# A change to a kernel

A Trainium2 kernel in raw Bass. Each change is traced through the code before it is run; then its result is given, and at the end why.

## The inputs

From the reference program:

~~~python
kernel_name = 'mk_macaron_d1_jaxref_r8_c7bf56'
~~~

The reference program's inputs, by name, type and shape:

~~~text
L0_attn_x: float32 [16, 512, 128]
L0_attn_in_proj_w: float32 [644, 128]
L0_attn_out_proj_w: float32 [128, 256]
L0_attn_A_log: float32 [4]
L0_attn_dt_bias: float32 [4]
L0_attn_Dparam: float32 [4]
L0_attn_ln_w: float32 [256]
L0_attn_ln_b: float32 [256]
L0_attn_ni_w: float32 [128]
L0_attn_ni_b: float32 [128]
L0_attn_no_w: float32 [128]
L0_attn_no_b: float32 [128]
L0_ffn_W_A: float32 [8, 64, 128]
L0_ffn_W_B: float32 [8, 256, 64]
L0_ffn_W_up: float32 [8, 256, 128]
L0_ffn_W_down: float32 [8, 128, 256]
~~~

## The kernel

This version passes the check below. Parts that the changes do not touch are left out, as marked.

~~~python
import numpy as np
import concourse.bass as bass
from concourse import mybir
from contextlib import ExitStack
F32 = mybir.dt.float32
BF16 = mybir.dt.bfloat16
I32 = mybir.dt.int32
U32 = mybir.dt.uint32
ALU = mybir.AluOpType
ACT = mybir.ActivationFunctionType
AX = mybir.AxisListType
P = 128
BATCH, SEQ, D = 16, 512, 128
TOK = BATCH * SEQ
TILES = TOK // P
SQ = 2
CHUNKS = SEQ // P
GT = SQ * CHUNKS
GROUPS = TILES // GT
SLOTS = 4
E, K2, R, F = 8, 2, 64, 256
INNER, STATE, HEADS, HD = 256, 64, 4, 64
# ... lines 23 to 28 stand in the diff
C_DT, C_BC = NZX, NZX + HEADS
NDB = HEADS + STATE
# ... lines 31 to 41 left out
LOG_CAP = float(np.log(0.99))
C_ID, C_TRI, C_STRICT, C_LAST = 0, P, 2 * P, 3 * P
C_IOTA = 4 * P
# ... lines 45 to 51 stand in the diff
        self.eng, self.sem, self.n = eng, sem, 0
    def __call__(self, ins):
        self.n += 1
        return ins.then_inc(self.sem, 1)
    def sync(self, upto=None):
        self.eng.wait_ge(self.sem, upto or self.n)
    def restart(self):
        self.sync()
        self.eng.sem_clear(self.sem)
        self.n = 0
def macaron(nc, x, consts, wA_T, wA, wB_T, wUp_T, wDn_T, in_T, out_T, vecs, dt_bias, A_log, Dparam,
            no_w, no_b, out, debug=None):
    ctx = ExitStack()
    with ctx:
        def sb(name, shape, dt=F32):
            return ctx.enter_context(nc.sbuf_tensor(name, shape, dt))
        def ps(name, shape=(P, 512), dt=F32):
# ... lines 69 to 76 stand in the diff
        WAT = sb("WAT", [P, E * R])
        work = sb("work", [P, 3, GT, INNER])
# ... lines 79 to 82 left out
        WIN = sb("WIN", [P, NZX + HEADS + 2 * STATE])
        WOUT = sb("WOUT", [P, 2, D])
        ident, tri = cst[:, C_ID:C_ID + P], cst[:, C_TRI:C_TRI + P]
        lastrow = cst[:, C_LAST:C_LAST + P]
        strict_bf = sb("strict_bf", [P, P], BF16)
        tri_bf = sb("tri_bf", [P, P], BF16)
# ... lines 89 to 95 stand in the diff
        Dh = sb("Dh", [P, HEADS])
# ... lines 97 to 106 stand in the diff
        sq = G_sq[:, 1:3].rearrange("p q (j a) d -> p q j (a d)", j=E // 2)
        ss, sc = sb("ss", [P, GT, E]), sb("sc", [P, GT, E])
        nt1, nt2 = sb("nt1", [P, GT * E]), sb("nt2", [P, GT * E])
        mx, mi = sb("mx", [P, GT, 8]), sb("mi", [P, GT, 8], U32)
        mif = sb("mif", [P, GT, K2])
# ... lines 112 to 125 stand in the diff
        yT = GW[:, :, :].rearrange("p k (t j) -> p k t j", j=P)
        row_f, exp_f = sb("row_f", [P, ETILES]), sb("exp_f", [P, ETILES])
# ... lines 128 to 130 left out
        ex = wide[:, E * (F + D):]
        def ex_part(at, *shape):
# ... lines 133 to 142 stand in the diff
        BTs, CTs = sb("BTs", [STATE, GT, P]), sb("CTs", [STATE, GT, P])
        Bt, Binf = sb("Bt", [P, GT, STATE]), sb("Binf", [P, GT])
# ... lines 145 to 148 left out
        S = sb("S", [STATE, SQ, 2, INNER])
        kmax, bnd = sb("kmax", [P, SQ, HEADS]), sb("bnd", [P, GT, HEADS])
        ok_state, ok_decay = sb("ok_state", [P, GT, HEADS]), sb("ok_decay", [P, GT, HEADS])
        state_u = sb("state_u", [P, 2, 2, STATE])
        state, step_u = state_u[:, 0], state_u[:, 1]
# ... lines 154 to 160 stand in the diff
        v, pe, act, pool, sp = nc.vector, nc.tensor, nc.scalar, nc.gpsimd, nc.sync
        loaded, loaded_first = sem("loaded"), sem("loaded_first")
# ... lines 163 to 170 stand in the diff
            eng.wait_ge(semaphore, value)
            eng.sem_inc(passed, 1)
# ... lines 173 to 193 left out
        def norm_stats(ch, name, srcs, scale=1.0, eps=EPS, order=range(GT), before={}):
# ... lines 195 to 208 left out
        def normalise(name, t, dst, src):
            _, rstd, shift = norms[name]
            return act.activation(dst, src, ACT.Identity, scale=rstd[:, t:t + 1], bias=shift[:, t:t + 1])
        def tiles_of(arr, g):
            return [arr[:, bass.ds((g * GT + t) * D, D)] for t in range(GT)]
        def route_sems(n, slots, T, gate, scores):
            names = ("norm_ready", "rows_ready", "rowsT_made", "rowsT_ready", "gate_made", "squared", "summed",
                     "chosen", "ranked", "diff_ready", "diff_exp", "placed")
            sems = {k: sem(f"gate{n}_{k}") for k in names}
            sems["n"] = min(n, 2) - 1
# ... lines 219 to 224 stand in the diff
            norm_stats(ch, "rows", srcs)
            v.sem_inc(r["norm_ready"], 1)
        def route_choose(ch, r, g, q):
# ... lines 228 to 230 left out
            else:
# ... lines 232 to 236 left out
                v.sem_inc(r["summed"], 1)
# ... lines 238 to 246 left out
            v.tensor_tensor(ediff[:, :], mx[:, :, 1], mx[:, :, 0], ALU.subtract).then_inc(r["diff_ready"], 1)
# ... lines 248 to 253 left out
            v.tensor_tensor(OH_[:, bass.ds(g * (GT * K2 * E), GT * K2 * E)].rearrange("p (n e) -> p n e", e=E), iota,
                            mif[:, :, :].rearrange("p t c -> p (t c)").unsqueeze(2).broadcast_to([P, GT * K2, E]),
                            ALU.is_equal).then_inc(r["chosen"], 1)
        def route_place(ch, r, g, q, turn):
            ranks = B[1]
            v.wait_ge(r["diff_exp"], g + 1)
            ch(v.tensor_scalar(den[:, :], eexp[:, :], 2.0, 2.0, ALU.mult, ALU.add))
# ... lines 261 to 269 stand in the diff
            ch.sync()
            ch(v.tensor_tensor(base[:, :], ranks[:, GT * E:(GT + 1) * E], base[:, :], ALU.add))
            for c in range(K2):
                oh = OH_[:, bass.ds(g * (GT * K2 * E), GT * K2 * E)].rearrange("p (t c e) -> p t c e", c=K2, e=E)
# ... lines 274 to 291 stand in the diff
            half, j = divmod(k, E // 2)
            if k == 0:
                pe.wait_ge(r["rowsT_ready"], g * 2 + 2)
# ... lines 295 to 297 left out
        def route_pe_gate_by_token(r, g, t):
            pe.wait_ge(r["rowsT_ready"], g * 2 + (t // 4 + 1))
# ... lines 300 to 302 left out
        def route_pe_scores(r, g, q, half):
            pe.wait_ge(r["squared"], g * E + (half + 1) * (E // 2))
            for t in range(half * 4, (half + 1) * 4):
                for j in range(E // 2):
                    last = pe.matmul(B[r["scores"][q]][:, t * E:(t + 1) * E], sq[:, half, j, (t % 4) * P:(t % 4 + 1) * P],
                                     cst[:, C_BLK + j * E:C_BLK + (j + 1) * E], start=j == 0, stop=j == E // 2 - 1)
            if half == 1:
                last.then_inc(r["summed"], 1)
# ... lines 311 to 316 left out
        def route_pe_rank(r, g):
# ... lines 318 to 323 left out
            for before in range(1, GT + 1):
                for c in range(K2):
                    last = pe.matmul(B[1][:, before * E:(GT + 1) * E], ones_bf[:, :], oh[:, 0:GT + 1 - before, c, :],
                                     start=False, stop=before == GT and c == K2 - 1)
            last.then_inc(r["ranked"], 1)
        def route_act_rows(r, g, q, turn, srcs, tiles=range(GT)):
            if tiles[0] == 0:
# ... lines 331 to 337 stand in the diff
                act.wait_ge(r["rowsT_made"], g * 2 + (half + 1))
                act.activation(xT[:, half * 4 * P:(half + 1) * 4 * P], B[r["T"][half]][:, :], ACT.Copy)\
                    .then_inc(r["rowsT_ready"], 1)
# ... lines 341 to 346 left out
        def route_act_exp(r, g):
            act.wait_ge(r["diff_ready"], g + 1)
            act.activation(eexp[:, :], ediff[:, :], ACT.Exp).then_inc(r["diff_exp"], 1)
        def route_pool(r, n, g, q):
            wait_on(pool, r["placed"], g + 1)
            for t in range(GT):
                for c in range(K2):
# ... lines 354 to 360 stand in the diff
            ch.sync()
            v.sem_inc(zidx_ready, 1)
            ch(v.tensor_scalar(cnt_i[:, :], cnt[:, :], float(P - 1), None, ALU.add))
            ch.sync()
            ch(v.tensor_scalar(cnt_i[:, :], cnt_i[:, :], 7, None, ALU.arith_shift_right))
            ch.sync()
            ch(v.tensor_copy(ntl[:, :], cnt_i[:, :]))
            ch.sync()
            ch(v.tensor_copy(tend[:, 0:1], ntl[:, 0:1]))
            ch.sync()
# ... lines 371 to 380 stand in the diff
            ch(v.tensor_tensor(below[:, :, :], row_f[:, :].unsqueeze(2).broadcast_to([P, ETILES, E]),
                               tend[:, :].unsqueeze(1).broadcast_to([P, ETILES, E]), ALU.is_ge))
            ch.sync()
            ch(v.tensor_reduce(exp_f[:, :], below[:, :, :], AX.X, ALU.add))
            ch.sync()
            ch(v.tensor_tensor(below[:, :, :], below[:, :, :], tadj[:, :].unsqueeze(1).broadcast_to([P, ETILES, E]), ALU.mult))
            ch.sync()
            ch(v.tensor_reduce(row_f[:, :], below[:, :, :], AX.X, ALU.add))
            ch(v.tensor_scalar(tab_expert[:, :], exp_f[:, :], float(E - 1), None, ALU.min))
            ch.sync()
# ... lines 391 to 412 stand in the diff
            sems["stored"] = [sem(f"ex{n}_stored{u}") for u in range(4)]
# ... lines 414 to 425 left out
        def used(eng, semaphore, j, ahead):
            if not isinstance(j, int) or j + ahead >= 2:
                eng.wait_ge(semaphore, j + (ahead - 1))
        def experts_pe(s, tab_ready):
            regs = [pe.alloc_register(f"expert{s['n']}_{w}") for w in range(8)]
            def rows_T(j, u, turn, ahead):
# ... lines 432 to 438 stand in the diff
                used(pe, s["h_ready"], j, ahead)
                pe.matmul(B[2 + at][:, :], xrT[:, at, :], WUG_[:, bass.ds(expert * (2 * F), 2 * F)], start=True, stop=True)\
                    .then_inc(s["ug_made"], 1)
            def hidden_T(j, u):
                pe.wait_ge(s["h_ready"], j + 1)
                used(pe, s["hT_ready"], j, 0)
                for k in range(2):
                    last = pe.transpose(B[4 + u % 2][:, k * P:(k + 1) * P], hh[:, u % 2, k * P:(k + 1) * P], ident)
                last.then_inc(s["hT_made"], 1)
            def down(j, u, behind, expert):
                at = (u - behind) % 2
                pe.wait_ge(s["hT_ready"], j + (1 - behind))
                used(pe, s["y_ready"], j, -behind)
                for k in range(2):
                    last = pe.matmul(B[6 + at][:, 0:D], hT[:, at, k, :],
                                     WDT_[:, bass.ds(expert * (2 * D) + k * D, D)], start=k == 0, stop=k == 1)
                last.then_inc(s["y_made"], 1)
            def expert_of(u):
                return pe.snap(regs[u % 8], min_val=0, max_val=E - 1)
            def step(j, u, turn):
# ... lines 459 to 470 left out
                if u % 4 == 1 and exists(j, 3):
                    at = (u + 3) % 8
# ... lines 473 to 475 left out
            pe.wait_ge(tab_ready, 1)
            turns_of_tiles(pe, step)
        def experts_act(s):
            def silu(j, u, ahead):
                at = (u + ahead) % 2
                act.wait_ge(s["ug_made"], j + (ahead + 1))
                used(act, s["h_ready"], j, ahead)
                act.activation(sg[:, at, :], B[2 + at][:, F:2 * F], ACT.Silu).then_inc(s["silu_ready"], 1)
            def keep_y(j, u, turn, behind):
                at = (u - behind) % 4
# ... lines 486 to 492 stand in the diff
                if exists(j, 1):
                    silu(j, u, 1)
                if exists(j, -1):
                    keep_y(j, u, turn, 1)
                if isinstance(j, int) and j == ETILES - 1:
# ... lines 498 to 505 stand in the diff
            def hidden(j, u, ahead):
                at = (u + ahead) % 2
                v.wait_ge(s["silu_ready"], j + (ahead + 1))
                used(v, s["hT_made"], j, ahead)
# ... lines 510 to 520 stand in the diff
                used(v, s["y_made"], j, 0)
                v.tensor_copy(hT[:, u % 2, :, :].rearrange("p c k -> p (c k)"), B[4 + u % 2][:, 0:2 * P])\
                    .then_inc(s["hT_ready"], 1)
            turns_of_tiles(v, step)
        def experts_sp(s, n, r, tab_ready, swept, slots):
            for q in range(slots):
                sp.wait_ge(r["scattered"][q], 16 * GT * K2 * (GROUPS // slots))
            sp.wait_ge(swept, 16 * E)
            sp.wait_ge(zeroed[n], 16)
            sp.wait_ge(tab_ready, 1)
# ... lines 531 to 559 stand in the diff
        def heads(a):
            return a.rearrange("p (h c) -> p h c", c=HD)
        m = {k: sem(f"mix_{k}") for k in (
            "combined", "norm_ready", "xh_ready", "xhT_made", "xhT_ready", "dt_made", "bcT_made", "Bt_ready",
# ... lines 564 to 574 stand in the diff
            first, second = isinstance(g, int) and g == 0, isinstance(g, int) and g <= 1
# ... lines 576 to 589 left out
            v.sem_inc(m["dt_in"], 1)
# ... lines 591 to 629 left out
        def finish_norm(ch, c):
            v.wait_ge(m["o_made"], c + 1)
            for half in range(2):
                at = slice(half * 4, (half + 1) * 4)
# ... lines 634 to 650 left out
        def chunks_dve(ch, c):
# ... lines 652 to 660 left out
            for half in range(2):
                at = slice(half * 4, (half + 1) * 4)
# ... lines 663 to 720 left out
        def mix_pe(r, g, c, general=False):
            first, second = isinstance(g, int) and g == 0, isinstance(g, int) and g <= 1
            for t in range(GT):
                pe.wait_ge(m["xh_ready"], c * GT + (t + 1))
                last = pe.transpose(B[2 + t // 4][:, (t % 4) * P:(t % 4 + 1) * P], xh[:, t, :], ident)
# ... lines 726 to 729 left out
            for t in range(GT):
                last = pe.matmul(B[6 + t // 4][:, (t % 4) * NDB:(t % 4 + 1) * NDB], xhT[:, t, :], WIN[:, C_DT:C_DT + NDB],
# ... lines 732 to 748 left out
            else:
# ... lines 750 to 755 left out
                for i in range(GT):
                    last = pe.matmul(B[6 + i // 4][:, (i % 4) * P:(i % 4 + 1) * P], BTs[:, i, :], CTs[:, i, :], start=True, stop=True)
# ... lines 758 to 800 left out
        def mix_act(r, g, c, general=False):
# ... lines 802 to 804 left out
                normalise("x1", t, xh[:, t, :], tiles_of(X_, g)[t]).then_inc(m["xh_ready"], 1)
# ... lines 806 to 858 left out
            for half in range(2):
                act.wait_ge(m["ynT_made"], c * 2 + (half + 1))
                for k in range(2):
                    last = act.activation(yT[:, k, half * 4:(half + 1) * 4, :].rearrange("p t j -> p (t j)"), B[2 + 2 * half + k][:, :],
# ... lines 863 to 962 left out
        def general_pe(c):
            g = c - GROUPS
            pe.wait_ge(gen["log_ready"], g + 1)
            for i in range(GT):
                last = pe.matmul(B[6][:, i * STATE:(i + 1) * STATE], xhT[:, i, :],
                                 WIN[:, C_BC + STATE:C_BC + 2 * STATE], start=True, stop=True)
            last.then_inc(gen["c_made"], 1)
            for q in range(SQ):
# ... lines 971 to 973 left out
                for t in range(CHUNKS):
# ... lines 975 to 978 left out
                    for k in range(2):
                        part = slice(k * P, (k + 1) * P)
                        pe.transpose(B[4 + k][:, t * P:(t + 1) * P], xw[:, i, part], ident)
                        last = pe.transpose(B[7 * k][:, t * P:(t + 1) * P], decay_w[:, i, part], ident)
                last.then_inc(gen["T_made"], 1)
                pe.wait_ge(gen["scanned"], seq + 1)
                for t in range(CHUNKS):
                    for k in range(2):
                        at = (t % 2) * INNER + k * P
                        last = pe.transpose(B[4 + t // 2][:, at:at + P], ys_T[:, k, t * P:(t + 1) * P], ident)
                last.then_inc(gen["y_made"], 1)
# ... lines 990 to 995 left out
        def general_sp(g):
            blocks = SQ * SEQ // BLOCK
            wait_on(sp, gen["bc_ready"], g + 1)
            sp.dma_start(bc_rows.rearrange("o (t p n) -> (o p) t n", p=P, n=2 * STATE), bc[:, :, :]).then_inc(gen["bc_stored"], 16)
            wait_on(sp, gen["bc_stored"], g * 16 + 16)
            def block_in(blk):
                sp.dma_start(bc_all, bc_rows[:, bass.ds(blk * (BLOCK * 2 * STATE), BLOCK * 2 * STATE)]
                             .broadcast_to([P, BLOCK * 2 * STATE])).then_inc(gen["block_in"], 16)
            block_in(0)
            with sp.Fori(1, blocks) as blk:
                sp.wait_ge(gen["block_used"], g * blocks + blk)
                block_in(blk)
        def flagged(eng):
# ... lines 1009 to 1018 stand in the diff
            part = [slice(k * TILES // 4, (k + 1) * TILES // 4) for k in range(4)]
            x_tiles = x.rearrange("(n p) d -> p n d", p=P)
            sp.dma_start(cst[:, :], consts).then_inc(loaded_first, 16)
            sp.dma_start(X[:, part[0], :], x_tiles[:, part[0], :]).then_inc(loaded_x[0], 16)
            sp.dma_start(WAT[:, :], wA_T).then_inc(loaded_first, 16)
            for k in range(1, 4):
                sp.dma_start(X[:, part[k], :], x_tiles[:, part[k], :]).then_inc(loaded_x[k], 16)
            sp.dma_start(WA, wA).then_inc(loaded, 16)
            sp.dma_start(WBT, wB_T).then_inc(loaded, 16)
            sp.dma_start(WUG[:, :, 0:F], wUp_T).then_inc(loaded, 16)
            sp.dma_start(WDT[:, :, :, :], wDn_T).then_inc(loaded, 16)
            sp.dma_start(vec[:, :], vecs).then_inc(loaded, 16)
            for dst, src in ((nAb, A_log), (dtb, dt_bias), (Dh, Dparam), (now, no_w), (nob, no_b)):
# ... lines 1032 to 1061 stand in the diff
            ch(v.memset(ok_state[:, :, :], 1.0))
            ch(v.memset(ok_decay[:, :, :], 1.0))
# ... lines 1064 to 1072 stand in the diff
                route_norm(ch, r1, g, tiles_of(X_, g))
            norm_in(0)
            for g in range(GROUPS):
                if g < GROUPS - 1:
                    norm_in(g + 1)
# ... lines 1078 to 1084 stand in the diff
            ch.sync()
# ... lines 1086 to 1092 stand in the diff
                ch.restart()
            with v.Fori(3, GROUPS) as g:
# ... lines 1095 to 1101 left out
            v.sem_inc(gen["flag_sum"], 1)
            v.wait_ge(gen["flag_sum"], 2)
            ch(v.tensor_scalar(flag[:, :], B[7][:, 0:1], P - 0.5, None, ALU.is_lt))
            ch.restart()
# ... lines 1106 to 1115 stand in the diff
                with v.Fori(3, GROUPS) as g:
                    mix_dve(again, r3, g, g + GROUPS, True)
# ... lines 1118 to 1132 stand in the diff
            with v.Fori(1, GROUPS // 2) as turn:
                combine_last(turn)
# ... lines 1135 to 1141 stand in the diff
                for t in range(GT):
                    if t == 5 and g > 0:
# ... lines 1144 to 1169 left out
        def _(_e):
# ... lines 1171 to 1180 left out
            act.activation(nAb[:, :], nAb[:, :], ACT.Exp).then_inc(A_exp, 1)
            for e in range(E):
                act.wait_ge(wab_ready, e + 1)
                act.activation(WUG[:, e, F:2 * F], B[2 + e % 4][:, 0:F], ACT.Copy).then_inc(wab_kept, 1)
# ... lines 1185 to 1190 left out
            with act.If(flagged(act)):
                act.wait_ge(r2["scattered"][0], 16 * GT * K2 * GROUPS)
# ... lines 1193 to 1199 left out
        def _(_e):
# ... lines 1201 to 1223 stand in the diff
                for g in range(2):
# ... lines 1225 to 1228 left out
                for g in range(GROUPS - 2, GROUPS):
# ... lines 1230 to 1246 stand in the diff
    from concourse.bass_utils import run_bass_kernel_spmd
    a = {k.replace("L0_", ""): np.asarray(i) for k, i in inputs.items()}
    cc = np.ascontiguousarray
    k, m = np.arange(P)[:, None], np.arange(P)[None, :]
    consts = np.zeros((P, C_N), np.float32)
    consts[:, C_ID:C_ID + P] = k == m
    consts[:, C_TRI:C_TRI + P] = k <= m
    consts[:, C_STRICT:C_STRICT + P] = k < m
    consts[P - 1, C_LAST:C_LAST + P] = 1
# ... lines 1256 to 1261 stand in the diff
    consts[:, C_ROW:C_ROW + ETILES] = np.arange(ETILES) * P
    win = a["attn_in_proj_w"].T
    o = 2 * INNER
    win = np.concatenate([win[:, 0:o], win[:, o + 2 * STATE:], win[:, o:o + 2 * STATE]], axis=1)
    halves = lambda w: w.reshape(2, P).T
    arrays = {
        "x": cc(a["attn_x"].reshape(TOK, D)),
        "consts": consts,
        "wA_T": cc(a["ffn_W_A"].transpose(2, 0, 1).reshape(D, E * R)),
        "wA": cc(a["ffn_W_A"].transpose(1, 0, 2).reshape(R, E * D)),
        "wB_T": cc(a["ffn_W_B"].transpose(2, 0, 1).reshape(R, E * F)),
        "wUp_T": cc(a["ffn_W_up"].transpose(2, 0, 1)),
        "wDn_T": cc(a["ffn_W_down"].transpose(2, 0, 1).reshape(2, P, E, D).transpose(1, 2, 0, 3)),
# ... lines 1275 to 1290 left out
~~~

## The check

Each version is built for the chip and then run in the instruction-level simulator with its race detector on. The run must end, and the outputs must be finite and agree with the reference within bounds. A version can fail by a data race, a semaphore race, a deadlock, NaN or inf, wrong values, a read of memory that it has not written, or a refusal by the build. The simulator fills memory that was never written with NaN and refuses most reads of bytes that still belong to an earlier tile.

## Change 1, to the kernel above

~~~diff
--- before.py
+++ after.py
@@ -23,6 +23,8 @@
 REG = TOK + P
 ETILES = TOK * K2 // P + E
 SPARE = E * P
+ROW = D + 4
+C_W, C_DW, C_E2, C_TOKEN = D, D + 1, D + 2, D + 3
 EPS = 1e-5
 MAGIC = float(0x5F3759DF)
 NZX = 2 * INNER
@@ -45,7 +47,9 @@
 C_REG = C_IOTA + E
 C_PART = C_REG + E
 C_ROW = C_PART + 1
-C_BLK = C_ROW + ETILES
+C_TOK = C_ROW + ETILES
+C_DUM = C_TOK + GT
+C_BLK = C_DUM + ROW
 C_N = C_BLK + E * E // 2
 class Chain:
     def __init__(self, eng, sem):
@@ -69,8 +73,8 @@
             return ctx.enter_context(nc.psum_tensor(name, list(shape), dt))
         def sem(name):
             return ctx.enter_context(nc.semaphore(name))
-        xg = [nc.dram_tensor(f"rows_by_expert{n}", (E * REG + SPARE, D), F32).ap() for n in range(2)]
-        yg = [nc.dram_tensor(f"expert_results{n}", (ETILES * P, D), F32).ap() for n in range(2)]
+        xg = [nc.dram_tensor(f"rows_by_expert{n}", (E * REG + SPARE, ROW), F32).ap() for n in range(2)]
+        yg = [nc.dram_tensor(f"expert_results{n}", (K2 * TOK + P, D), F32).ap() for n in range(2)]
         X = sb("X", [P, TILES, D])
         X2 = sb("X2", [P, TILES, D])
         cst = sb("cst", [P, C_N])
@@ -89,7 +93,7 @@
         ones_bf = sb("ones_bf", [P, P], BF16)
         zeros_bf = sb("zeros_bf", [P, P], BF16)
         ones = sb("ones", [P, P])
-        zeros = sb("zeros", [P, D])
+        dummy = cst[:, C_DUM:C_DUM + ROW]
         vec = sb("vec", [P, 6])
         nAb = sb("nAb", [P, HEADS])
         dtb = sb("dtb", [P, HEADS])
@@ -97,10 +101,12 @@
         Dbc = sb("Dbc", [P, INNER])
         now, nob = sb("now", [P, D]), sb("nob", [P, D])
         OH = sb("OH", [P, TILES * K2, E], BF16)
-        SLOT = sb("SLOT", [P, TILES * K2])
-        W12s = [sb(f"W12_{n}", [P, TILES, K2]) for n in range(2)]
+        slot_f = sb("slot_f", [P, GT * K2])
+        tokens = sb("tokens", [P, GT])
         base = sb("base", [P, E])
-        xn = [sb("xn", [P, GT, D])] + [X2[:, k * GT:(k + 1) * GT] for k in range(SLOTS - 1)]
+        rows_X2 = X2[:, :, :].rearrange("p n d -> p (n d)")[:, 0:(SLOTS - 1) * GT * ROW]\
+            .rearrange("p (q t d) -> p q t d", q=SLOTS - 1, t=GT)
+        xn = [sb("xn", [P, GT, ROW])] + [rows_X2[:, k] for k in range(SLOTS - 1)]
         xT = sb("xT", [P, GT * P])
         G_sq = sb("G_sq", [P, 3, GT * K2, D])
         G = G_sq[:, 0:2]
@@ -112,14 +118,13 @@
         pre = sb("pre", [P, GT, E])
         pick = sb("pick", [P, GT * K2, E])
         slot_u = [sb(f"slot_u{q}", [P, GT * K2], U32) for q in range(SLOTS)]
-        slot_g = [sb(f"slot_g{n}", [P, GT * K2], U32) for n in range(2)]
         ediff, eexp, den = sb("ediff", [P, GT]), sb("eexp", [P, GT]), sb("den", [P, GT])
         st = sb("st", [P, GT, 6])
         lnv = sb("lnv", [P, GT])
         norms = {n: (sb(f"mv_{n}", [P, GT, 2]), sb(f"rstd_{n}", [P, GT]), sb(f"shift_{n}", [P, GT]))
                  for n in ("x1", "rows", "y", "o")}
         cnt, cnt_i, ntl, tend = sb("cnt", [P, E]), sb("cnt_i", [P, E], I32), sb("ntl", [P, E]), sb("tend", [P, E])
-        toff, tadj = sb("toff", [P, E]), sb("tadj", [P, E])
+        tadj = sb("tadj", [P, E])
         GW = sb("GW", [P, 2, GT * P])
         below = GW[:, :, :].rearrange("p k n -> p (k n)")[:, 0:ETILES * E].rearrange("p (j e) -> p j e", e=E)
         Gm, Wb = GW[:, 0].rearrange("p (t k) -> p t k", k=P), GW[:, 1].bitcast(BF16).rearrange("p (t n) -> p t n", n=INNER)
@@ -133,10 +138,11 @@
             n = int(np.prod(shape))
             names = "abc"[:len(shape)]
             return ex[:, at:at + n].rearrange(f"p ({' '.join(names)}) -> p {' '.join(names)}", **dict(zip(names, shape)))
-        xr, yo = ex_part(0, 4, D), ex_part(4 * D, 4, D)
-        xrT, hT = ex_part(8 * D, 2, P), ex_part(10 * D, 2, 2, P)
-        sg, hh = ex_part(14 * D, 2, F), ex_part(14 * D + 2 * F, 2, F)
-        SLOTU = sb("SLOTU", [P, TILES * K2], U32)
+        xr, yo = ex_part(0, 4, ROW), ex_part(4 * ROW, 4, D)
+        at = 4 * (ROW + D)
+        xrT, hT = ex_part(at, 2, P), ex_part(at + 2 * D, 2, 2, P)
+        sg, hh = ex_part(at + 6 * D, 2, F), ex_part(at + 6 * D + 2 * F, 2, F)
+        is_2nd, w_row, y_row = sb("is_2nd", [P, 8]), sb("w_row", [P, 8]), sb("y_row", [P, 8], I32)
         fin = work[:, 0:2].rearrange("p k t n -> p (k t n)").rearrange("p (q t d) -> p q t d", q=4, d=D)[:, 0:2]
         xh, xhT = sb("xh", [P, GT, D]), sb("xhT", [P, GT, P])
         ob = sb("ob", [P, GT, D])
@@ -154,7 +160,6 @@
         ok_all, flag = sb("ok_all", [P, 1]), sb("flag", [P, 1], I32)
         X_, X2_ = X[:, :, :].rearrange("p n d -> p (n d)"), X2[:, :, :].rearrange("p n d -> p (n d)")
         OH_ = OH[:, :, :].rearrange("p n e -> p (n e)")
-        W12_ = [w[:, :, :].rearrange("p n c -> p (n c)") for w in W12s]
         WUG_ = WUG[:, :, :].rearrange("p e f -> p (e f)")
         WDT_ = WDT[:, :, :, :].rearrange("p e c d -> p (e c d)")
         B = [ps(f"bank{n}") for n in range(8)]
@@ -163,8 +168,8 @@
         loaded_x = [sem(f"loaded_x{k}") for k in range(4)]
         wab_ready, wab_kept = sem("wab_ready"), sem("wab_kept")
         zeroed, swept = [sem(f"zeroed{n}") for n in range(2)], [sem(f"swept{n}") for n in range(2)]
-        A_exp, zeros_ready = sem("A_exp"), sem("zeros_ready")
-        dve_own, pool_own = sem("dve_own"), sem("pool_own")
+        A_exp, masks_ready = sem("A_exp"), sem("masks_ready")
+        dve_own = sem("dve_own")
         block = ctx.enter_context(nc.Block())
         passed = sem("passed")
         def wait_on(eng, semaphore, value):
@@ -219,6 +224,9 @@
             sems["T"], sems["gate"], sems["scores"] = T, gate, scores
             sems["scattered"] = [sem(f"gate{n}_scattered{q}") for q in range(slots)]
             return sems
+        def start_counts(ch):
+            ch(v.tensor_copy(base[:, :], cst[:, C_REG:C_REG + E]))
+            ch(v.tensor_copy(tokens[:, :], cst[:, C_TOK:C_TOK + GT]))
         def route_norm(ch, r, g, srcs):
             if not isinstance(g, int) or g > 0:
                 wait_on(v, r["rows_ready"], g * GT)
@@ -261,9 +269,16 @@
             ch.sync()
             ch(v.reciprocal(den[:, :], den[:, :]))
             ch.sync()
-            w = W12_[r["n"]][:, bass.ds(g * (GT * K2), GT * K2)].rearrange("p (t c) -> p t c", c=K2)
-            ch(v.tensor_copy(w[:, :, 0], den[:, :]))
-            ch(v.tensor_tensor(w[:, :, 1], den[:, :], eexp[:, :], ALU.mult))
+            if not isinstance(turn, int) or turn > 0:
+                wait_on(v, r["scattered"][q], turn * (16 * GT * K2))
+            row = xn[q]
+            ch(v.tensor_copy(row[:, :, C_W:C_W + 1], den[:, :].unsqueeze(2)))
+            ch(v.scalar_tensor_tensor(out=row[:, :, C_DW:C_DW + 1], in0=eexp[:, :].unsqueeze(2), scalar=-1.0,
+                                      in1=den[:, :].unsqueeze(2), op0=ALU.add, op1=ALU.mult))
+            ch(v.tensor_copy(row[:, :, C_E2:C_E2 + 1], mif[:, :, 1:2]))
+            ch(v.tensor_copy(row[:, :, C_TOKEN:C_TOKEN + 1], tokens[:, :].unsqueeze(2)))
+            ch.sync()
+            ch(v.tensor_scalar(tokens[:, :], tokens[:, :], float(GT * P), None, ALU.add))
             v.wait_ge(r["ranked"], g + 1)
             ch(v.tensor_tensor(pre[:, :, :], ranks[:, 0:GT * E].rearrange("p (t e) -> p t e", e=E),
                                base[:, :].unsqueeze(1).broadcast_to([P, GT, E]), ALU.add))
@@ -274,18 +289,15 @@
                 ch(v.tensor_tensor(pick[:, :, :].rearrange("p (t c) e -> p t c e", c=K2)[:, :, c, :], oh[:, :, c, :],
                                    pre[:, :, :], ALU.mult))
             ch.sync()
-            slots = SLOT[:, bass.ds(g * (GT * K2), GT * K2)]
-            ch(v.tensor_reduce(slots, pick[:, :, :], AX.X, ALU.add))
-            ch.sync()
-            if not isinstance(turn, int) or turn > 0:
-                wait_on(v, r["scattered"][q], turn * (16 * GT * K2))
-            v.tensor_copy(slot_u[q][:, :], slots).then_inc(r["placed"], 1)
+            ch(v.tensor_reduce(slot_f[:, :], pick[:, :, :], AX.X, ALU.add))
+            ch.sync()
+            v.tensor_copy(slot_u[q][:, :], slot_f[:, :]).then_inc(r["placed"], 1)
         def route_pe_transpose(r, g, q):
             after(pe, r["rowsT_ready"], g * 2)
             for t in range(GT):
                 pe.wait_ge(r["rows_ready"], g * GT + (t + 1))
                 at = (t % 4) * P
-                last = pe.transpose(B[r["T"][t // 4]][:, at:at + P], xn[q][:, t, :], ident)
+                last = pe.transpose(B[r["T"][t // 4]][:, at:at + P], xn[q][:, t, 0:D], ident)
                 if t % 4 == 3:
                     last.then_inc(r["rowsT_made"], 1)
         def route_pe_gate(r, g, k):
@@ -331,7 +343,7 @@
                 act.wait_ge(r["norm_ready"], g + 1)
                 after(act, r["scattered"][q], turn * (16 * GT * K2))
             for t in tiles:
-                normalise("rows", t, xn[q][:, t, :], srcs[t]).then_inc(r["rows_ready"], 1)
+                normalise("rows", t, xn[q][:, t, 0:D], srcs[t]).then_inc(r["rows_ready"], 1)
         def route_act_T(r, g):
             after(act, r["gate_made"], g * E)
             for half in range(2):
@@ -354,7 +366,7 @@
                     i = t * K2 + c
                     pool.indirect_dma_start(xg[n], bass.IndirectOffsetOnAxis(ap=slot_u[q][:, i:i + 1], axis=0),
                                             xn[q][:, t, :], None).then_inc(r["scattered"][q], 16)
-        def tables(ch, tab_ready, zidx_ready, slots_ready):
+        def tables(ch, tab_ready, zidx_ready):
             reg = cst[:, C_REG:C_REG + E]
             ch(v.tensor_copy(zidx[:, :], base[:, :]))
             ch(v.tensor_tensor(cnt[:, :], base[:, :], reg, ALU.subtract))
@@ -371,10 +383,8 @@
             for e in range(1, E):
                 ch(v.tensor_tensor(tend[:, e:e + 1], tend[:, e - 1:e], ntl[:, e:e + 1], ALU.add))
                 ch.sync()
-            ch(v.tensor_tensor(toff[:, :], tend[:, :], ntl[:, :], ALU.subtract))
             ch(v.tensor_scalar(tadj[:, :], ntl[:, :], -float(P), float(REG), ALU.mult, ALU.add))
             ch.sync()
-            ch(v.scalar_tensor_tensor(out=toff[:, :], in0=toff[:, :], scalar=float(P), in1=reg, op0=ALU.mult, op1=ALU.subtract))
             rows = cst[:, C_ROW:C_ROW + ETILES]
             ch(v.tensor_scalar(row_f[:, :], rows, 1.0 / P, None, ALU.mult))
             ch.sync()
@@ -391,22 +401,14 @@
             ch(v.tensor_tensor(tab_row[:, :], row_f[:, :], rows, ALU.add))
             ch.sync()
             v.sem_inc(tab_ready, 1)
-            n = TILES * K2
-            ch(v.tensor_tensor(below[:, 0:n, :], OH[:, :, :], toff[:, :].unsqueeze(1).broadcast_to([P, n, E]), ALU.mult))
-            ch.sync()
-            ch(v.tensor_reduce(row_f[:, 0:n], below[:, 0:n, :], AX.X, ALU.add))
-            ch.sync()
-            ch(v.tensor_tensor(SLOTU[:, :], SLOT[:, :], row_f[:, 0:n], ALU.add))
-            ch.sync()
-            v.sem_inc(slots_ready, 1)
         def sweep(n, zidx_ready, swept):
             sp.wait_ge(zidx_ready, 1)
             for e in range(E):
                 row = sp.value_load(zidx[0:1, e:e + 1], min_val=0, max_val=E * REG - P)
-                sp.dma_start(xg[n][bass.ds(row, P), :], zeros[:, :]).then_inc(swept, 16)
+                sp.dma_start(xg[n][bass.ds(row, P), :], dummy).then_inc(swept, 16)
         def expert_sems(n):
             names = ("rowsT_made", "rowsT_ready", "ug_made", "silu_ready", "h_ready", "hT_made", "hT_ready",
-                     "y_made", "y_ready")
+                     "y_made", "y_ready", "told")
             sems = {k: sem(f"ex{n}_{k}") for k in names}
             sems["n"] = n
             sems["in"] = [sem(f"ex{n}_in{u}") for u in range(4)]
@@ -432,7 +434,7 @@
                 at = (u + ahead) % 4
                 pe.wait_ge(s["in"][at], turn * 32 + ((u + ahead) // 4) * 16 + 16)
                 used(pe, s["rowsT_ready"], j, ahead)
-                pe.transpose(B[at % 2][:, 0:P], xr[:, at, :], ident).then_inc(s["rowsT_made"], 1)
+                pe.transpose(B[at % 2][:, 0:P], xr[:, at, 0:D], ident).then_inc(s["rowsT_made"], 1)
             def up(j, u, ahead, expert):
                 at = (u + ahead) % 2
                 pe.wait_ge(s["rowsT_ready"], j + (ahead + 1))
@@ -486,7 +488,8 @@
                 act.wait_ge(s["y_made"], j + (1 - behind))
                 if not isinstance(j, int) or j - behind >= 4:
                     act.wait_ge(s["stored"][at], turn * 32 + ((u - behind) // 4) * 16)
-                act.activation(yo[:, at, :], B[6 + at % 2][:, 0:D], ACT.Copy).then_inc(s["y_ready"], 1)
+                w = w_row[:, (u - behind) % 8:(u - behind) % 8 + 1]
+                act.activation(yo[:, at, :], B[6 + at % 2][:, 0:D], ACT.Copy, scale=w).then_inc(s["y_ready"], 1)
             def step(j, u, turn):
                 if isinstance(j, int) and j == 0:
                     silu(0, 0, 0)
@@ -498,8 +501,16 @@
                     keep_y(j, u, turn, 0)
             turns_of_tiles(act, step)
         def experts_dve(s):
-            def keep_rows_T(j, u, ahead):
-                at = (u + ahead) % 2
+            def keep_rows_T(j, u, turn, ahead):
+                at, at4, at8 = (u + ahead) % 2, (u + ahead) % 4, (u + ahead) % 8
+                if not isinstance(j, int) or j + ahead >= 8:
+                    v.wait_ge(s["stored"][at4], turn * 32 + ((u + ahead) // 4 - 1) * 16)
+                v.wait_ge(s["in"][at4], turn * 32 + ((u + ahead) // 4) * 16 + 16)
+                flag_, col = is_2nd[:, at8:at8 + 1], lambda c: xr[:, at4, c:c + 1]
+                v.tensor_scalar(flag_, col(C_E2), exp_f[:, bass.ds(j + ahead, 1)], None, ALU.is_equal).then_inc(s["told"], 1)
+                v.wait_ge(s["told"], j + (ahead + 1))
+                v.tensor_scalar(w_row[:, at8:at8 + 1], flag_, col(C_DW), col(C_W), ALU.mult, ALU.add)
+                v.tensor_scalar(y_row[:, at8:at8 + 1], flag_, float(TOK), col(C_TOKEN), ALU.mult, ALU.add)
                 v.wait_ge(s["rowsT_made"], j + (ahead + 1))
                 used(v, s["ug_made"], j, ahead)
                 v.tensor_copy(xrT[:, at, :], B[at][:, 0:P]).then_inc(s["rowsT_ready"], 1)
@@ -510,11 +521,11 @@
                 v.tensor_tensor(hh[:, at, :], sg[:, at, :], B[2 + at][:, 0:F], ALU.mult).then_inc(s["h_ready"], 1)
             def step(j, u, turn):
                 if isinstance(j, int) and j == 0:
-                    keep_rows_T(0, 0, 0)
-                    keep_rows_T(0, 0, 1)
+                    keep_rows_T(0, 0, 0, 0)
+                    keep_rows_T(0, 0, 0, 1)
                     hidden(0, 0, 0)
                 if exists(j, 2):
-                    keep_rows_T(j, u, 2)
+                    keep_rows_T(j, u, turn, 2)
                 if exists(j, 1):
                     hidden(j, u, 1)
                 v.wait_ge(s["hT_made"], j + 1)
@@ -531,29 +542,25 @@
             def step(j, u, turn):
                 row = sp.value_load(tab_row[0:1, bass.ds(j, 1)], min_val=0, max_val=E * REG + SPARE - P)
                 if not isinstance(j, int) or j >= 4:
-                    sp.wait_ge(s["rowsT_made"], j - 3)
+                    sp.wait_ge(s["rowsT_ready"], j - 3)
                 sp.dma_start(xr[:, u % 4, :], xg[n][bass.ds(row, P), :]).then_inc(s["in"][u % 4], 16)
             turns_of_tiles(sp, step)
         def experts_pool(s, n):
             def step(j, u, turn):
-                pool.wait_ge(s["y_ready"], j + 1)
-                pool.dma_start(yg[n][bass.ds(j * P, P), :], yo[:, u % 4, :]).then_inc(s["stored"][u % 4], 16)
+                wait_on(pool, s["y_ready"], j + 1)
+                pool.indirect_dma_start(yg[n], bass.IndirectOffsetOnAxis(ap=y_row[:, u:u + 1], axis=0),
+                                        yo[:, u % 4, :], None).then_inc(s["stored"][u % 4], 16)
             turns_of_tiles(pool, step)
         def all_stored(eng, s):
             for u in range(4):
                 eng.wait_ge(s["stored"][u], 16 * (ETILES // 4))
-        def gather(n, g, q, own, gathered):
-            pool.tensor_copy(slot_g[q][:, :], SLOTU[:, bass.ds(g * (GT * K2), GT * K2)]).then_inc(pool_own, 1)
-            wait_on(pool, pool_own, own)
-            for i in range(GT * K2):
-                pool.indirect_dma_start(G[:, q, i, :], None, yg[n],
-                                        bass.IndirectOffsetOnAxis(ap=slot_g[q][:, i:i + 1], axis=0)).then_inc(gathered, 16)
-        def combine(ch, n, g, q, srcs, dst):
+        def load_results(n, g, q, arrived):
             for c in range(K2):
-                for t in range(GT):
-                    w = W12_[n][:, bass.ds(g * (GT * K2) + (t * K2 + c), 1)]
-                    ch(v.scalar_tensor_tensor(out=dst[t], in0=G[:, q, t * K2 + c, :], scalar=w,
-                                              in1=srcs[t] if c == 0 else dst[t], op0=ALU.mult, op1=ALU.add))
+                sp.dma_start(G[:, q, c * GT:(c + 1) * GT, :],
+                             yg[n][bass.ds(g * (GT * P) + c * TOK, GT * P), :].rearrange("(t p) d -> p t d", p=P)).then_inc(arrived, 16)
+        def combine(ch, q, src, dst):
+            for c in range(K2):
+                ch(v.tensor_tensor(dst, src if c == 0 else dst, G[:, q, c * GT:(c + 1) * GT, :].rearrange("p t d -> p (t d)"), ALU.add))
                 ch.sync()
         def per_head(a):
             return a.unsqueeze(2).broadcast_to([a.shape[0], HEADS, HD])
@@ -564,11 +571,12 @@
             "bcT_ready", "dt_in", "dt_exp", "decay_ready", "cum_made", "exps_ready", "zx_made", "tanh_ready", "xw_ready",
             "cb_made", "Gm_ready", "Binf_ready", "wb_ready", "state_made", "S_ready", "y_made", "bound_ready",
             "y_scaled", "skip_ready", "skipped", "y_gated", "y_norm_ready", "yn_ready", "ynT_made", "yT_ready", "o_made", "o_used", "o_norm_ready", "on_ready", "x1_kept")}
-        gathered_m = sem("gathered_m")
+        arrived_m = sem("arrived_m")
         def mix_dve(ch, r, g, c, general=False):
             if not general:
-                v.wait_ge(gathered_m, (c + 1) * (16 * GT * K2))
-                combine(ch, 0, g, 0, tiles_of(X_, g), tiles_of(X_, g))
+                v.wait_ge(arrived_m, (c + 1) * (16 * K2))
+                x1 = X_[:, bass.ds(g * (GT * D), GT * D)]
+                combine(ch, 0, x1, x1)
                 v.sem_inc(m["combined"], 1)
             norm_stats(ch, "x1", tiles_of(X_, g), 1.0 + EPS, EPS * EPS)
             v.sem_inc(m["norm_ready"], 1)
@@ -1009,10 +1017,10 @@
             eng.wait_ge(gen["flag_ready"], 1)
             return eng.value_load(flag[0:1, 0:1], min_val=0, max_val=1) > 0
         r1, e1 = route_sems(1, SLOTS, (4, 5), (6, 7), None), expert_sems(1)
-        tab1, zidx1, slots1 = sem("tab1_ready"), sem("zidx1_ready"), sem("slots1_ready")
+        tab1, zidx1 = sem("tab1_ready"), sem("zidx1_ready")
         r2, r3, e2 = route_sems(2, 1, (6, 7), (6, 7), (0,)), route_sems(3, 1, (6, 7), (6, 7), (1,)), expert_sems(2)
-        tab2, zidx2, slots2 = sem("tab2_ready"), sem("zidx2_ready"), sem("slots2_ready")
-        gathered_f = [sem(f"gathered_f{q}") for q in range(2)]
+        tab2, zidx2 = sem("tab2_ready"), sem("zidx2_ready")
+        arrived_f = [sem(f"arrived_f{q}") for q in range(2)]
         combined_f, stored_f = sem("combined_f"), [sem(f"stored_f{q}") for q in range(2)]
         @block.sync
         def _(_e):
@@ -1032,30 +1040,32 @@
                 sp.dma_start(dst[:, :], src.broadcast_to([P, src.shape[1]])).then_inc(loaded, 16)
             sp.dma_start(WIN[:, :], in_T).then_inc(loaded, 16)
             sp.dma_start(WOUT[:, :, :], out_T).then_inc(loaded, 16)
-            sp.wait_ge(zeros_ready, 1)
+            sp.wait_ge(loaded_first, 16 * 2)
             for n in range(2):
-                sp.dma_start(xg[n][E * REG:E * REG + SPARE, :].rearrange("(p n) d -> p n d", p=P), zeros[:, :].unsqueeze(1).broadcast_to([P, SPARE // P, D]))\
+                sp.dma_start(xg[n][E * REG:E * REG + SPARE, :].rearrange("(p n) d -> p n d", p=P), dummy.unsqueeze(1).broadcast_to([P, SPARE // P, ROW]))\
                     .then_inc(zeroed[n], 16)
             sweep(0, zidx1, swept[0])
             experts_sp(e1, 0, r1, tab1, swept[0], SLOTS)
+            all_stored(sp, e1)
+            load_results(0, 0, 0, arrived_m)
+            with sp.Fori(1, GROUPS) as g:
+                sp.wait_ge(m["combined"], g)
+                load_results(0, g, 0, arrived_m)
             with sp.If(flagged(sp)):
                 with sp.Fori(0, GROUPS) as g:
                     general_sp(g)
             sweep(1, zidx2, swept[1])
             experts_sp(e2, 1, r2, tab2, swept[1], 1)
-            def store(g, q):
-                sp.wait_ge(combined_f, g + 1)
-                sp.dma_start(out[bass.ds(g * (GT * P), GT * P), :].rearrange("(t p) d -> p t d", p=P), fin[:, q, :, :])\
-                    .then_inc(stored_f[q], 16)
-            with sp.Fori(0, GROUPS // 2) as turn:
+            all_stored(sp, e2)
+            for q in range(2):
+                load_results(1, q, q, arrived_f[q])
+            with sp.Fori(1, GROUPS // 2) as turn:
                 for q in range(2):
-                    store(turn * 2 + q, q)
-            for q in range(2):
-                sp.wait_ge(stored_f[q], 16 * (GROUPS // 2))
+                    sp.wait_ge(combined_f, turn * 2 + (q - 1))
+                    load_results(1, turn * 2 + q, q, arrived_f[q])
         @block.vector
         def _(_e):
             ch = Chain(v, dve_own)
-            ch(v.memset(zeros[:, :], 0.0))
             ch(v.memset(ones_bf[:, :], 1.0))
             ch(v.memset(zeros_bf[:, :], 0.0))
             ch(v.memset(ones[:, :], 1.0))
@@ -1064,9 +1074,9 @@
             v.wait_ge(loaded_first, 16 * 2)
             ch(v.tensor_copy(strict_bf[:, :], cst[:, C_STRICT:C_STRICT + P]))
             ch(v.tensor_copy(tri_bf[:, :], tri))
-            ch(v.tensor_copy(base[:, :], cst[:, C_REG:C_REG + E]))
+            start_counts(ch)
             ch.restart()
-            v.sem_inc(zeros_ready, 1)
+            v.sem_inc(masks_ready, 1)
             def norm_in(g):
                 if g % 2 == 0:
                     v.wait_ge(loaded_x[g // 2], 16)
@@ -1078,7 +1088,7 @@
                 route_choose(ch, r1, g, g % SLOTS)
                 route_place(ch, r1, g, g % SLOTS, g // SLOTS)
                 ch.restart()
-            tables(ch, tab1, zidx1, slots1)
+            tables(ch, tab1, zidx1)
             v.wait_ge(A_exp, 1)
             ch(v.tensor_scalar(nAb[:, :], nAb[:, :], -1.0, None, ALU.mult))
             ch(v.tensor_scalar(Dh[:, :], Dh[:, :], 0.5, None, ALU.mult))
@@ -1086,7 +1096,7 @@
             ch(v.tensor_copy(heads(Dbc[:, :]), per_head(Dh[:, :])))
             ch.restart()
             experts_dve(e1)
-            ch(v.tensor_copy(base[:, :], cst[:, C_REG:C_REG + E]))
+            start_counts(ch)
             ch.sync()
             for g in range(3):
                 mix_dve(ch, r2, g, g)
@@ -1106,10 +1116,9 @@
             v.sem_inc(gen["flag_ready"], 1)
             with v.If(flagged(v)):
                 v.wait_ge(r2["scattered"][0], 16 * GT * K2 * GROUPS)
-                v.tensor_copy(base[:, :], cst[:, C_REG:C_REG + E]).then_inc(dve_own, 1)
-                v.wait_ge(dve_own, 1)
-                v.sem_clear(dve_own)
                 again = Chain(v, dve_own)
+                start_counts(again)
+                again.restart()
                 for g in range(3):
                     mix_dve(again, r3, g, g + GROUPS, True)
                     again.restart()
@@ -1118,15 +1127,15 @@
                     again.restart()
                 last_dve(again, r3, GROUPS - 1, 2 * GROUPS - 1)
                 again.restart()
-            tables(ch, tab2, zidx2, slots2)
+            tables(ch, tab2, zidx2)
             ch.restart()
             experts_dve(e2)
             def combine_last(turn):
                 for q in range(2):
                     g = turn * 2 + q
-                    v.wait_ge(gathered_f[q], (turn + 1) * (16 * GT * K2))
+                    v.wait_ge(arrived_f[q], (turn + 1) * (16 * K2))
                     after(v, stored_f[q], turn * 16)
-                    combine(ch, 1, g, q, tiles_of(X2_, g), [fin[:, q, t, :] for t in range(GT)])
+                    combine(ch, q, X2_[:, bass.ds(g * (GT * D), GT * D)], fin[:, q, :, :].rearrange("p t d -> p (t d)"))
                     v.sem_inc(combined_f, 1)
                 ch.restart()
             combine_last(0)
@@ -1135,7 +1144,7 @@
         @block.tensor
         def _(_e):
             pe.wait_ge(loaded_first, 16 * 2)
-            pe.wait_ge(zeros_ready, 1)
+            pe.wait_ge(masks_ready, 1)
             for g in range(GROUPS + 1):
                 if g < GROUPS:
                     route_pe_transpose(r1, g, g % SLOTS)
@@ -1201,23 +1210,15 @@
             for g in range(GROUPS):
                 route_pool(r1, 0, g, g % SLOTS)
             experts_pool(e1, 0)
-            all_stored(pool, e1)
-            pool.wait_ge(slots1, 1)
-            gather(0, 0, 0, 1, gathered_m)
             def turn_of_mixer(g):
-                more = not (isinstance(g, int) and g == GROUPS - 1)
-                if more:
-                    pool.wait_ge(m["combined"], g + 1)
-                    gather(0, g + 1, 0, g + 2, gathered_m)
                 if not isinstance(g, int) or g >= 2:
                     route_pool(r2, 1, g - 2, 0)
                 skip_and_gate(g)
                 keep_x1(g, g)
             for g in range(2):
                 turn_of_mixer(g)
-            with pool.Fori(2, GROUPS - 1) as g:
+            with pool.Fori(2, GROUPS) as g:
                 turn_of_mixer(g)
-            turn_of_mixer(GROUPS - 1)
             for g in range(GROUPS - 2, GROUPS):
                 route_pool(r2, 1, g, 0)
             with pool.If(flagged(pool)):
@@ -1230,17 +1231,15 @@
                     route_pool(r3, 1, g, 0)
                 pool.wait_ge(r3["scattered"][0], 16 * GT * K2 * GROUPS)
             experts_pool(e2, 1)
-            all_stored(pool, e2)
-            pool.wait_ge(slots2, 1)
-            def gather_last(g, q):
-                gather(1, g, q, g + (GROUPS + 1), gathered_f[q])
+            def store(g, q):
+                pool.wait_ge(combined_f, g + 1)
+                pool.dma_start(out[bass.ds(g * (GT * P), GT * P), :].rearrange("(t p) d -> p t d", p=P), fin[:, q, :, :])\
+                    .then_inc(stored_f[q], 16)
+            with pool.Fori(0, GROUPS // 2) as turn:
+                for q in range(2):
+                    store(turn * 2 + q, q)
             for q in range(2):
-                gather_last(q, q)
-            with pool.Fori(1, GROUPS // 2) as turn:
-                for q in range(2):
-                    g = turn * 2 + q
-                    pool.wait_ge(combined_f, g - 1)
-                    gather_last(g, q)
+                pool.wait_ge(stored_f[q], 16 * (GROUPS // 2))
 def kernel(**inputs):
     import numpy as np
     import concourse.bacc as bacc
@@ -1256,6 +1255,9 @@
     consts[:, C_IOTA:C_IOTA + E] = np.arange(E)
     consts[:, C_REG:C_REG + E] = np.arange(E) * REG
     consts[:, C_PART] = np.arange(P)
+    consts[:, C_TOK:C_TOK + GT] = np.arange(GT) * P + k
+    consts[:, C_DUM + C_E2] = -1
+    consts[:, C_DUM + C_TOKEN] = K2 * TOK + np.arange(P)
     for j in range(E // 2):
         for e in range(E):
             consts[:, C_BLK + j * E + e] = 2 * j + np.arange(P) // R == e
~~~

### Trace

1. Hunks in order.
   - Row width becomes `ROW = D + 4` = 132. `xg` takes that width and `yg` becomes `K2 * TOK + P` = 16512 rows.
   - `cst` gains C_TOK (8 columns) and C_DUM (132). `zeros` becomes the slice `dummy`.
   - SLOT, W12s, SLOTU, slot_g, toff, `pool_own` and the slots semaphores go. `slot_f`, `tokens`, `is_2nd`, `w_row`, `y_row` and `told` come.
   - `xn` slots 1 to 3 are re-cut from X2, and the `ex` parts are re-cut.
   - `route_place` writes four extra columns into `xn[q]`, and its `scattered` wait moves up.
   - `experts_dve` computes weight and destination, `experts_act` scales, and `experts_pool` scatters into `yg`.
   - `experts_sp` waits on `rowsT_ready` instead of `rowsT_made`.
   - Pool's gathers become SP loads (`arrived_m`, `arrived_f`), and the final stores move from SP to Pool.

2. Shapes and space. X2 holds 64·128 = 8192 floats, and the re-cut slots use 3·8·132 = 3168. The `ex` parts end at 1040 + 768 + 1024 = 2832 floats, where they ended at 2816. The line defining `wide` is left out, so 16 more floats cannot be checked against its end. SBUF shrinks on balance: SLOT, SLOTU, W12s and `zeros` free 640 floats against about 230 added.

3. Constants. `C_TOK` holds t·128 + p. The dummy has E2 = -1, token 16384 + p, and zeros elsewhere. SP waits `sp.wait_ge(loaded_first, 16 * 2)`, the full count of both DMAs, before it uses `dummy`. Later sweeps run after that wait. The operand is written under its new name before its first read.

4. Row columns. With `den` = 1/(2+2e), W = den and DW = (e-1)·den, so W + DW = e·den, the old second weight. `tokens` is copied, then `ch.sync()`, then raised by 1024. Group g therefore carries 1024g + 128t + p, exact in fp32. Is the row complete before Pool scatters it? The `ch.sync()` calls precede the instruction that increments `placed`, and `route_pool` waits on `placed`.

5. Reuse of `xn[q]`. The `scattered` wait at turn·256 now precedes the column writes. ACT already waits on the same value before normalising that slot, and it feeds `ranked`. Moving the wait earlier therefore adds no new dependency, and r2 with its single slot gains no cycle.

6. Expert DVE, tile t = j + ahead. Its `stored` wait equals 16·(t//4) - 16. For t = 8 (turn 0, u = 6, ahead 2) that is 16, so tile 0 is stored. For turn 1, u = 0, ahead 2 (t = 10) it is 32 + (0-1)·16 = 16, tile 2 stored. The last tile, 135, gives 16·33 - 16 = 512, its 32nd predecessor in slot 3, which is tile 127. In each case tile t-8 has released `w_row` and `y_row`.

7. Can two stores in one slot be in flight and satisfy that wait early? ACT's `keep_y` for t-4 waits 16·((t-4)//4), so t-8 is finished before t-4 can be stored. At most one DMA per `stored` semaphore is outstanding.

8. Same-engine read after write: `is_2nd` increments `told`, and `v.wait_ge(s["told"], j + (ahead + 1))` precedes both readers. `w_row` and `y_row` carry no increment, but the later `rowsT_ready` copy on DVE follows them. The Trainium skill describes the VectorE queue as strict FIFO, and ACT's read follows through PE's `y_made`. Pool follows through `y_ready`. The chain reaches both.

9. `xr` reuse. DVE now reads columns of `xr`, and SP must not refill too soon. `sp.wait_ge(s["rowsT_ready"], j - 3)` covers tile j-4 completely: PE's transpose through DVE's `rowsT_made` wait, and the column reads that precede the copy. The old `rowsT_made` would not have covered the latter.

10. Operands. The two pointer scalars DW and W are both fp32. The ACT Copy takes a `[P,1]` scale from SBUF, and an ACTIVATE accepts a per-partition scale. `exp_f` may be 8 for spare tiles; dummies hold -1, so the flag is 0 and the weight 0. `exp_f` has 136 columns and is finished before `tab_ready`; DVE itself wrote it, with syncs.

11. Destinations. Real rows get token or token + 8192. Each token has two distinct experts, so all 16384 rows are written once. The loads read `g*1024 + c*8192` onward, which matches. Swept rows have consecutive p, so one partial tile has distinct dummy destinations.

12. Spare tiles: the rearrangement `(p n) d`, n = 8, gives rows 8p..8p+7 the same token 16384 + p. A spare tile therefore repeats each of 16 destinations eight times. Different tiles also meet in the 128 dummy rows with up to four scatters outstanding. Is that a fault? The Trainium skill says a repeated scatter index leaves one writer's data. Every writer here carries zeros (zero input, no bias seen, weight 0), and no `load_results` range reaches row 16384. Values are unaffected, but overlapping unordered DRAM writes remain if the detector resolves indirect indices. This suspicion is not closed by any line.

13. Mixer loads. SP issues group 0 after `all_stored`, then group g after `combined` ≥ g. DVE increments `combined` only after `combine` synced, so G[:,0] is free. `arrived_m` needs 32 per group, and the next pair starts only afterwards. `sq` occupies slots 1 and 2, so slot 0 does not collide.

14. Last loads. Turn 1 waits `combined_f` ≥ 1 for q = 0 and ≥ 2 for q = 1; turn 3 waits 5 and 6. These release the matching G half. Pool's store waits g + 1, DVE waits `stored_f` before reusing `fin`, and Pool waits for 64 on each at the end.

15. Removed waits. Pool no longer waits for `combined` in `turn_of_mixer`; that wait only guarded its gathers. `Fori(2, GROUPS)` includes the last group once. SP finishes its loop without needing later Pool or general work, so no cycle appears. `start_counts(again)` and `restart` replace the manual clear.

16. Weighing: ordering, counts and formulas close. The riskiest new access is the indirect scatter into `yg`. For live rows it is closed by unique tokens, the `stored` waits and SP's `all_stored`. Its dummy rows collide only in zeros that nothing reads, so the remaining doubt is a reported data race there. A pass is the forecast.

Verdict before the run: it passes the check (chance of passing: 68 in 100).

### Result

The version failed with a data race.

~~~text
RaceCondition: Single-core race (core 0)
WRITE(expert_results0) without proper synchronization with prior op WRITE(expert_results0) that updates ex1_stored0 to 544, but this WRITE only waited on ex1_stored0 >= 528. Both are SDMA packets (numbered per (queue, engine) ring, over the whole run, in the order their producers registered them): prior is packet #260 on SWDGE queue 0 (qPoolDynamic) engine 2; current is packets on SWDGE queue 0 (qPoolDynamic) engines 0,1 (#261 on engine 0): one is a single packet on engine 2 and the other is sprayed over several engines, of which that one is not known to move, alone, the bytes both touch, so n [cut]
Prior Instruction I-14352 :  PL DMACopy out=[dt.float32@expert_results0_set:[[128, 16512], [1, 128]]] in=[dt.float32@work_set+3600:[[6144, 128], [1, 128]], dt.int32@y_row_set+4:[[8, 128], [1, 1]], R[Pool_last_index_14350]] queue=qPoolDynamic mode=Copy oob_is_err=True cce_op=AluOpType.bypass single_packet=False ant_dge_precooked=False  update:S[ex1_stored0]+=16
Current Instruction I-14357 :  PL DMACopy out=[dt.float32@expert_results0_set:[[128, 16512], [1, 128]]] in=[dt.float32@work_set+3728:[[6144, 128], [1, 128]], dt.int32@y_row_set+5:[[8, 128], [1, 1]], R[Pool_last_index_14355]] queue=qPoolDynamic mode=Copy oob_is_err=True cce_op=AluOpType.bypass single_packet=False ant_dge_precooked=False  update:S[ex1_stored1]+=16
~~~

## Trying a fix

Step 12 found it. Prior `y_row_set+4`, reaching `ex1_stored0` 544 = 34·16, is tile 132; current `y_row_set+5` is tile 133, covered only to 528. Both reach `K2 * TOK + p`. The dummies get distinct destinations within each DMA and among tiles in flight; serialising scatters would leave repeats inside one.

~~~diff
--- before.py
+++ after.py
@@ -75,5 +75,5 @@
             return ctx.enter_context(nc.semaphore(name))
         xg = [nc.dram_tensor(f"rows_by_expert{n}", (E * REG + SPARE, ROW), F32).ap() for n in range(2)]
-        yg = [nc.dram_tensor(f"expert_results{n}", (K2 * TOK + P, D), F32).ap() for n in range(2)]
+        yg = [nc.dram_tensor(f"expert_results{n}", (K2 * TOK + GT * P, D), F32).ap() for n in range(2)]
         X = sb("X", [P, TILES, D])
         X2 = sb("X2", [P, TILES, D])
@@ -144,4 +144,5 @@
         sg, hh = ex_part(at + 6 * D, 2, F), ex_part(at + 6 * D + 2 * F, 2, F)
         is_2nd, w_row, y_row = sb("is_2nd", [P, 8]), sb("w_row", [P, 8]), sb("y_row", [P, 8], I32)
+        tok_row = sb("tok_row", [P, 8])
         fin = work[:, 0:2].rearrange("p k t n -> p (k t n)").rearrange("p (q t d) -> p q t d", q=4, d=D)[:, 0:2]
         xh, xhT = sb("xh", [P, GT, D]), sb("xhT", [P, GT, P])
@@ -508,8 +509,10 @@
                 v.wait_ge(s["in"][at4], turn * 32 + ((u + ahead) // 4) * 16 + 16)
                 flag_, col = is_2nd[:, at8:at8 + 1], lambda c: xr[:, at4, c:c + 1]
+                tok_ = tok_row[:, at8:at8 + 1]
+                v.tensor_scalar(tok_, cst[:, C_TOK + at8:C_TOK + at8 + 1], float(K2 * TOK), col(C_TOKEN), ALU.add, ALU.min)
                 v.tensor_scalar(flag_, col(C_E2), exp_f[:, bass.ds(j + ahead, 1)], None, ALU.is_equal).then_inc(s["told"], 1)
                 v.wait_ge(s["told"], j + (ahead + 1))
                 v.tensor_scalar(w_row[:, at8:at8 + 1], flag_, col(C_DW), col(C_W), ALU.mult, ALU.add)
-                v.tensor_scalar(y_row[:, at8:at8 + 1], flag_, float(TOK), col(C_TOKEN), ALU.mult, ALU.add)
+                v.tensor_scalar(y_row[:, at8:at8 + 1], flag_, float(TOK), tok_, ALU.mult, ALU.add)
                 v.wait_ge(s["rowsT_made"], j + (ahead + 1))
                 used(v, s["ug_made"], j, ahead)
@@ -1258,5 +1261,5 @@
     consts[:, C_TOK:C_TOK + GT] = np.arange(GT) * P + k
     consts[:, C_DUM + C_E2] = -1
-    consts[:, C_DUM + C_TOKEN] = K2 * TOK + np.arange(P)
+    consts[:, C_DUM + C_TOKEN] = K2 * TOK + GT * P
     for j in range(E // 2):
         for e in range(E):
~~~

The minimum leaves real tokens alone and gives a dummy row 16384 + 128·at8 + p, unique within its tile and among eight successive tiles. Reuse follows the existing `stored` wait for tile t-8. `tok_row` is written before the DVE instruction that increments `told`, so its reader is ordered. Eight more SBUF floats fit in the freed space. The remaining risks are a detector that ignores actual indices and a later fault in the mixer or second expert pass. Chance of passing: 80 in 100.

The patched version passed the check.

The pass bears out that distinct destinations close the reported race; the patched version was not run on a chip. It is a cure: no wait is added, so scatters may still overlap. It gives up 896 more rows in each `yg` and one more DVE instruction per tile. Both expert passes share the patched lines. No run tested repeats inside one DMA alone, so their part in a failure is not proven.

## Why change 1 failed

The deciding rule is in the message: overlapping writes need synchronization. The Trainium skill's DMA page agrees that nothing orders DMAs across engines. Before the change each tile stored to its own rows, `yg[n][bass.ds(j * P, P), :]`, so these DMAs needed no order among themselves. By the code, colliding rows are zeros with weight 0, and `load_results` stops before row 16384, so only the checker objects (chip not run).

The trace in hindsight. Step 12 reached the place and then dismissed it: "Every writer here carries zeros ... Values are unaffected". It even wrote that the suspicion "is not closed by any line", yet step 16 forecast a pass. Harmless values do not answer a check that runs a race detector and counts two unordered writes to the same DRAM bytes as a failure.

The doubt whether the detector resolves indirect indices did not support a pass either: a pass then needs a detector that skips such overlaps, which no line shows. The runs answer the doubt: the patched version adds no wait between scatters and passes once the destinations of tiles in flight differ.

One concrete pair would have settled it. The last expert's partial tile, if it holds any dummy, writes 16384, since the sweep starts at its first unused row; the first spare tile writes 16384 too. They are neighbours in the tile order. The `stored` waits order tile t only after tiles up to t-4, and step 12 itself had counted up to four scatters outstanding.

Step 11's distinctness holds inside one partial tile only, not between tiles.

To carry over. When padding rows are scattered by index, list their destinations across all tiles that can be in flight together. Equal destinations without a wait or an explicit drain between the DMAs fail a race check even if every value is zero and never read.
